# A change to a kernel

A Trainium2 kernel in Tile. Each change is traced through the code before it is run; then its result is given, and at the end why.

## The inputs

From the reference program:

~~~python
kernel_name = 'mk_conv_preact_d2_conv_nchw48_42d280'
~~~

The reference program's inputs, by name, type and shape:

~~~text
x: float32 [1, 48, 256, 256]
L0_conv_w_qkv: float32 [144, 48]
L0_conv_w_dw: float32 [144, 1, 3, 3]
L0_conv_temperature: float32 [8, 1, 1]
L0_conv_w_proj: float32 [48, 48]
L1_conv_Ws: float32 [3, 64, 64]
L1_conv_Hs: float32 [3, 64, 64]
L1_conv_Cs: float32 [3, 48, 48]
~~~

## The kernel

This version passes the check below. Parts that the changes do not touch are left out, as marked.

~~~python
import math
from contextlib import ExitStack
import concourse.bass as bass
import concourse.tile as tile
from concourse import mybir
from concourse._compat import with_exitstack
from concourse.masks import make_identity
F32 = mybir.dt.float32
F32R = mybir.dt.float32r
AF = mybir.ActivationFunctionType
ALU = mybir.AluOpType
AX = mybir.AxisListType
PSUM = bass.MemoryType.PSUM
DRAM = bass.MemoryType.DRAM
C = 48
H = W = 256
HALF = H // 2
P2 = 2 * C
KS = 4
KK = KS * KS
NH = 8
HD = C * KK // NH
NT = (H // KS) * (W // KS)
NBORDER = (H // KS + 2) * (W // KS + 2) - NT
EPS = 1e-5
TMAX = 60.0
CH = 7
CR = 9
HC = 3 * C // NH
NP1 = CH * HC
NZ = NP1 // 3
PX = W // KS
H0 = 2
M0 = H0 * HC
M1 = (NH - H0) * HC
GROUPS = [(0, H0), (H0, NH)]
NOT = 3
TP = 256
T3 = 3
WS = 64
# ... lines 41 to 56 left out
):
    nc = tc.nc
    xc = x.rearrange("b c y x -> (b c) y x")
    oc = out.rearrange("b c y x -> (b c) y x")
    const = ctx.enter_context(tc.tile_pool(name="const", bufs=1))
    dram = ctx.enter_context(tc.tile_pool(name="dram", bufs=1, space=DRAM))
    TR = 2 * CR * KS + (CH - 1) * CR * KS
    CN = CR * PX
    t1 = [dram.tile([(h1 - h0) * HC, TR, W + 2], F32, name=f"t1_{h0}") for h0, h1 in GROUPS]
    qkv = [dram.tile([3, 3, CH, HD, CN + PX], F32, name=f"qkv{h}") for h in range(NH)]
    os_ = dram.tile([NT // TP, C * KK, TP], F32, name="os_")
    x1s = dram.tile([C, H, W], F32, name="x1s")
    ident = const.tile([128, 128], F32, name="ident")
    make_identity(nc, ident)
    ones = const.tile([C, 128], F32, name="ones")
    nc.vector.memset(ones, 1.0)
    tb = const.tile([1, NH], F32, name="tb")
    nc.gpsimd.dma_start(out=tb, in_=temp.rearrange("h a b -> (a b) h"))
    gm = const.tile([P2, P2], F32, name="gm")
    nc.gpsimd.dma_start(out=gm, in_=gmat)
    wq = const.tile([P2, 2 * M0], F32, name="wq")
    nc.vector.memset(wq, 0.0)
    wr = const.tile([64 + C, M1], F32, name="wr")
    wp = const.tile([P2, P2], F32, name="wp")
# ... lines 81 to 90 left out
    dwt = const.tile([NP1, NH, 9], F32, name="dwt")
# ... lines 92 to 96 left out
    nmx = const.tile([128, NH * NT // 128], F32, name="nmx")
    nc.vector.memset(nmx, 0.0)
    mean0 = const.tile([P2, 1], F32, name="mean0")
    rstd0 = const.tile([P2, 1], F32, name="rstd0")
    mean1 = const.tile([P2, 1], F32, name="mean1")
    rstd1 = const.tile([P2, 1], F32, name="rstd1")
    bias = const.tile([128, 2], F32, name="bias")
    same = const.tile([NP1, NP1], F32, name="same")
    nmul = const.tile([NP1, NH], F32, name="nmul")
    nadd = const.tile([NP1, 1], F32, name="nadd")
    nmul3 = const.tile([NP1, NH], F32, name="nmul3")
    def group_stats(st, mean, rstd, pool, pspool, behind=lambda: None):
        mv = pool.tile([P2, 2], F32, name="mv")
        nc.vector.bn_aggr(mv, st.rearrange("p n s -> p (n s)"))
        pm = pspool.tile([P2, 1], F32, name="pm", tag="pstat")
        nc.tensor.matmul(pm, lhsT=gm, rhs=mv[:, 0:1], start=True, stop=True)
        behind()
        nc.vector.tensor_copy(mean, pm)
        d = pool.tile([P2, 1], F32, name="gsd")
        nc.vector.tensor_sub(d, mv[:, 0:1], mean)
        e = pool.tile([P2, 1], F32, name="gse")
        nc.vector.scalar_tensor_tensor(e, d, d, mv[:, 1:2], ALU.mult, ALU.add)
        pv = pspool.tile([P2, 1], F32, name="pv", tag="pstat")
        nc.tensor.matmul(pv, lhsT=gm, rhs=e, start=True, stop=True)
        behind()
        f = pool.tile([P2, 1], F32, name="gsf")
        nc.vector.tensor_scalar_add(f, pv, EPS)
        g = pool.tile([P2, 1], F32, name="gsg")
        nc.scalar.activation(g, f, AF.Sqrt)
        nc.vector.reciprocal(rstd, g)
        return mv, e
    def pointwise(ps, dst, xs, on_vector=False):
        nc.tensor.matmul(ps[: 2 * M0], lhsT=wq, rhs=xs.rearrange("p a b -> p (a b)"), start=True, stop=True)
        src = ps[: 2 * M0].rearrange("p (a b) -> p a b", a=2)
        dst = dst[:, :, 1 : W + 1]
        if on_vector:
            nc.vector.tensor_scalar_add(dst, src, bias[: 2 * M0, 0:1])
        else:
            nc.scalar.activation(dst, src, AF.Identity, bias=bias[: 2 * M0, 0:1])
    def both_halves(t, y, n, base=0):
        return [t[:, base + s * HALF + y : base + s * HALF + y + n, :] for s in range(2)]
    class Strip:
        def __init__(self, j):
            self.j = j
        def load(self):
            self.xs = cv.tile([64 + C, 2, W], F32, name="xs", bufs=3)
            for s, rows in enumerate(both_halves(xc, 2 * self.j, 2)):
                nc.sync.dma_start(out=self.xs[s * 64 : s * 64 + C], in_=rows)
        def run(self, ps):
            self.ot = ots[self.j % len(ots)]
            for s in range(2):
                r = slice(s * 64, s * 64 + C)
                nc.tensor.matmul(
                    ps[:M1, s, :], lhsT=wr[r], rhs=self.xs[r].rearrange("p a b -> p (a b)"), start=True, stop=True
                )
            nc.scalar.activation(
                self.ot[:, :, 1 : W + 1],
                ps[:M1].rearrange("p s (a b) -> p (s a) b", a=2),
                AF.Identity,
                bias=bias[:M1, 1:2],
            )
        def store(self):
            for s, rows in enumerate(both_halves(t1[1], 2 * self.j, 2, base=1)):
                nc.sync.dma_start(out=rows, in_=self.ot[:, 2 * s : 2 * s + 2, :])
    class Depthwise:
        def __init__(self, h, r, pool=None):
            self.h, self.r = h, r
            self.pool, self.bufs = (pool, 4) if pool else (cv, 1)
        def load(self, engs=(nc.sync,)):
            g = [i for i, (h0, h1) in enumerate(GROUPS) if h0 <= self.h < h1][0]
            c0 = (self.h - GROUPS[g][0]) * HC
            self.pad = self.pool.tile([NP1, KS + 2, W + 2], F32, name="pad", bufs=2 * self.bufs)
            rows = t1[g][c0 : c0 + HC, self.r * KS : self.r * KS + CH * CR * KS, :]
            rows = rows.rearrange("(z c) (j y) x -> z j c y x", z=3, j=CH)[:, :, :, : KS + 2, :]
            for z in range(3):
                engs[z % len(engs)].dma_start(out=self.pad[z * NZ : (z + 1) * NZ], in_=rows[z])
        def first(self):
            self.acc = self.pool.tile([NP1, KS, W], F32, name="acc", bufs=2)
            nc.scalar.mul(self.acc, self.pad[:, 0:KS, 0:W], dwt[:, self.h, 0:1])
        def taps_on_tensor(self, diag, ps):
            for i in range(2):
                for tap in range(9):
                    dy, dx = divmod(tap, 3)
                    y = dy + 2 * i
                    nc.tensor.matmul(
                        ps[:, i, :],
                        lhsT=diag[:, tap, :],
                        rhs=self.pad[:, y : y + 2, dx : dx + W],
# ... lines 185 to 188 left out
        def tap(self, tap):
            dy, dx = divmod(tap, 3)
            nc.vector.scalar_tensor_tensor(
                self.acc,
                self.pad[:, dy : dy + KS, dx : dx + W],
                dwt[:, self.h, tap : tap + 1],
                self.acc,
                ALU.mult,
                ALU.add,
            )
        def square(self):
            self.sq = self.pool.tile([NP1, KS, W], F32, name="sq", tag="t4" if self.bufs == 1 else "sq", bufs=self.bufs)
            nc.scalar.activation(self.sq, self.acc, AF.Square)
        def reduce(self):
            self.ss = self.pool.tile([NP1, PX], F32, name="ss", bufs=self.bufs)
            nc.vector.tensor_reduce(self.ss, self.sq.rearrange("p a (x b) -> p x a b", b=KS), AX.XY, ALU.add)
        def norm(self):
            self.pn = one.tile([NP1, PX], F32, name="pn", tag="one")
            nc.tensor.matmul(self.pn, lhsT=same, rhs=self.ss, start=True, stop=True)
        def root(self, on_scalar=False):
            n = self.pool.tile([NP1, PX], F32, name="n", bufs=2)
            nc.vector.tensor_scalar_max(n, self.pn, 1e-24)
            y = self.pool.tile([NP1, PX], F32, name="y", bufs=2)
# ... lines 212 to 220 left out
            z = self.pool.tile([NP1, PX], F32, name="z", bufs=self.bufs)
# ... lines 222 to 230 left out
        def scale(self):
            acc = self.acc.rearrange("p a (x b) -> p a x b", b=KS)
            y = self.y.rearrange("p (u x v) -> p u x v", u=1, v=1).to_broadcast([NP1, KS, PX, KS])
            nc.vector.tensor_tensor(acc, acc, y, ALU.mult)
        def patches(self):
            self.o = self.pool.tile([NP1, KK, PX], F32, name="o", bufs=self.bufs)
            nc.scalar.copy(
                self.o.rearrange("p (a b) x -> p a b x", a=KS), self.acc.rearrange("p a (x b) -> p a b x", b=KS)
            )
        def high(self):
            self.oh = self.pool.tile([NP1, KK, PX], F32R, name="oh", bufs=self.bufs)
            nc.scalar.copy(self.oh, self.o)
        def low(self, eng=nc.vector):
            self.ol = self.pool.tile([NP1, KK, PX], F32R, name="ol", tag="t4", bufs=self.bufs)
            eng.tensor_sub(self.ol, self.o, self.oh.bitcast(F32))
        def store(self, parts=(0, 1, 2), eng=nc.gpsimd):
            px = slice(self.r * PX, (self.r + 1) * PX)
            for i in parts:
                p = slice(2 * NZ, NP1) if i == 2 else slice(0, 2 * NZ)
                eng.dma_start(
                    out=qkv[self.h][i].rearrange("z j (c k) n -> (z j c) k n", k=KK)[p, :, px],
                    in_=(self.o if i == 2 else (self.ol if i else self.oh).bitcast(F32))[p],
                )
    NB = NT // 128
    G = 2
    NM = NT // 512
    def load(to, src, n0, n1, eng=nc.sync):
        n = n0
        while n < n1:
            j = min(n // CN, CH - 1)
            m = min(n1, (j + 1) * CN if j < CH - 1 else NT)
            eng.dma_start(out=to[:, n - n0 : m - n0], in_=src[j, :, n - j * CN : m - j * CN])
            n = m
    def load_keys(kt, h, m, eng=nc.sync):
        col = m * 512, (m + 1) * 512
        k0, k1 = (qkv[h][i, 1] for i in range(2))
        to = kt.bitcast(F32)
        load(to[0:HD, 0, :], k0, *col, eng)
        load(to[HD:128, 0, :], k1[:, 0:32], *col, eng)
        load(to[0:64, 1, :], k1[:, 32:], *col, eng)
        load(to[64:128, 1, :], k1[:, 32:], *col, eng)
    def load_queries(qt, h, g):
        col = g * 256, (g + 1) * 256
        to = qt.bitcast(F32)
        for i in range(2):
            qi = qkv[h][i, 0]
            load(to[0:HD, i, :], qi, *col)
            load(to[HD:128, i, :], qi[:, 0:32], *col)
            load(to[i * 64 : (i + 1) * 64, 2, :], qi[:, 32:], *col)
    def logits(ps, qt, kts, q0, j):
        for i in range(2):
            for r in range(3):
                nc.tensor.matmul(
                    ps[:, i, :],
                    lhsT=qt[:, r, q0 : q0 + 128],
                    rhs=kts[2 * j + i][:, r // 2, :],
                    start=(r == 0),
                    stop=(r == 2),
                )
    def depthwise_all(h):
        rows = [Depthwise(h, r) for r in range(CR + 1)]
        rows[0].load()
        for i, d in enumerate(rows):
            if i < CR:
                rows[i + 1].load()
            d.first()
            for t in range(1, 9):
                d.tap(t)
            for f in (d.square, d.reduce, d.norm, d.root, d.scale, d.patches, d.high, d.low, d.store):
                f()
    def depthwise_first():
        with tc.tile_pool(name="dg", bufs=1) as dg, tc.tile_pool(name="dps", bufs=3, space=PSUM) as dps:
            diag = dg.tile([NP1, 9, NP1], F32, name="diag")
            for t in range(9):
                nc.gpsimd.tensor_scalar_mul(diag[:, t, :], ident[:NP1, :NP1], dwt[:, 0, t : t + 1])
            rows = [Depthwise(0, r, dg) for r in range(CR + 1)]
            on_tensor = [r for r in range(CR + 1) if r % 2 == 0 or r == CR]
            def taps(r):
                if r in on_tensor:
                    rows[r].taps_on_tensor(diag, dps.tile([NP1, 2, 512], F32, name="dps"))
                else:
                    rows[r].first()
                    for t in range(1, 9):
                        rows[r].tap(t)
            for d in rows[:2]:
                d.load((nc.sync, nc.scalar))
            for d in rows[2:6]:
                d.load()
            with tc.manual_schedule(engines={mybir.EngineType.PE}):
                taps(0)
                for i in range(0, CR + 1, 2):
                    if i + 1 not in on_tensor:
                        taps(i + 1)
                    taps(min(i + 2, CR))
                    for d in rows[i + 6 : i + 8]:
                        d.load()
                    for d in rows[i : i + 2]:
                        late = d.r >= CR - 1
                        d.square()
                        d.reduce()
                        d.norm()
                        d.root(on_scalar=True)
                        d.scale()
                        d.patches()
                        d.high()
                        d.store((0,), nc.sync)
                        d.low(nc.vector if late else nc.gpsimd)
                        d.store((1,), nc.sync if late else nc.gpsimd)
                        d.store((2,), nc.gpsimd if late else nc.sync)
    with tc.tile_pool(name="xn", bufs=1) as xnp, tc.tile_pool(name="cst", bufs=1) as cst, tc.tile_pool(
        name="nps", bufs=2, space=PSUM
    ) as nps, tc.tile_pool(name="pw", bufs=4, space=PSUM) as pw:
        zr = cst.tile([128, W + 2], F32, name="zr")
# ... lines 344 to 347 left out
        xr = xnp.tile([P2, HALF, W], F32, name="xr")
        parts = [16] * 7 + [8, 4, 4]
        st0 = cst.tile([P2, HALF * W // 512, 6], F32, name="st0")
# ... lines 351 to 363 left out
        for g, (w, k) in enumerate(((wq, P2), (wr, C))):
            m = w.shape[1]
            pb = nps.tile([128, 1], F32, name="pb0", tag="pstat")
            nc.tensor.matmul(pb[:m], lhsT=w[:k], rhs=mean0[:k], start=True, stop=True)
            nc.vector.tensor_scalar_mul(bias[:m, g : g + 1], pb[:m], -1.0)
        tabs = const.tile([1, 2], F32, name="tabs")
        nc.vector.tensor_reduce(tabs[:, 0:1], tb, AX.X, ALU.max)
        nc.vector.tensor_reduce(tabs[:, 1:2], tb, AX.X, ALU.min, negate=True)
        tlarge = const.tile([1, 1], F32, name="tlarge")
        nc.vector.tensor_reduce(tlarge, tabs, AX.X, ALU.max)
        large = const.tile([1, 1], mybir.dt.int32, name="large")
        nc.vector.tensor_single_scalar(large, tlarge, TMAX, ALU.is_gt)
        pick = cst.tile([2 * CH, NP1], F32, name="pick")
# ... lines 377 to 383 left out
        pk = nps.tile([NP1, NP1], F32, name="pk", bufs=1)
        nc.tensor.matmul(pk, lhsT=pick, rhs=pick, start=True, stop=True)
        nc.vector.tensor_copy(same, pk)
        row = cst.tile([1, NH + 1, NP1], F32, name="row")
# ... lines 388 to 393 left out
        nc.vector.memset(rv[:, :NH, 1], 1.0)
        nc.vector.memset(rv[:, NH, 2], 1.0)
        pr = nps.tile([NP1, NH + 1], F32, name="pr", bufs=1)
        for i in range(NH + 1):
            nc.tensor.matmul(pr[:, i : i + 1], lhsT=row[:, i, :], rhs=ones[0:1, 0:1], start=True, stop=True)
        nc.vector.tensor_copy(nmul, pr[:, :NH])
        nc.vector.tensor_copy(nadd, pr[:, NH : NH + 1])
        nc.vector.tensor_scalar_mul(nmul3, nmul, 0.375)
        OR = 8
        for y in range(0, HALF, OR):
            ot = xnp.tile([2 * M0, OR, W + 2], F32, name="ot0", bufs=4)
            nc.gpsimd.memset(ot[:, :, 0:1], 0.0)
            nc.gpsimd.memset(ot[:, :, W + 1 : W + 2], 0.0)
            for i in range(0, OR, 2):
                ps = pw.tile([128, 512], F32, name="pw")
                pointwise(ps, ot[:, i : i + 2, :], xr[:, y + i : y + i + 2, :], on_vector=(i // 2 % 2 == 1))
            for s, rows in enumerate(both_halves(t1[0], y, OR, base=1)):
                nc.sync.dma_start(out=rows, in_=ot[s * M0 : (s + 1) * M0])
    attention = ExitStack()
    convolution = ExitStack()
    cv = convolution.enter_context(tc.tile_pool(name="cv", bufs=1, side="right"))
    NX = 3
    one = attention.enter_context(tc.tile_pool(name="one", bufs=2, space=PSUM))
    ots = [cv.tile([M1, 4, W + 2], F32, name=f"ot{i}") for i in range(NOT)]
    for t in ots:
        nc.gpsimd.memset(t[:, :, 0:1], 0.0)
        nc.gpsimd.memset(t[:, :, W + 1 : W + 2], 0.0)
    depthwise_first()
    with tc.If(nc.values_load(large) > 0):
        with tc.tile_pool(name="sps", bufs=2, space=PSUM) as sps:
            for j in range(HALF // 2):
                w = Strip(j)
                w.load()
                w.run(sps.tile([128, 2, 512], F32, name="sps"))
                w.store()
        for h in range(1, NH):
            depthwise_all(h)
        with tc.tile_pool(name="mk", bufs=NM) as mk, tc.tile_pool(name="mq", bufs=2) as mq, tc.tile_pool(
            name="mps", bufs=2, space=PSUM
        ) as mps:
            for h in range(NH):
                kts = []
                for m in range(NM):
                    kt = mk.tile([128, 2, 512], F32R, name="mkt")
                    load_keys(kt, h, m)
                    kts.append(kt)
                for nb in range(NB):
                    if nb % 2 == 0:
                        qt = mq.tile([128, 3, 256], F32R, name="mqt")
                        load_queries(qt, h, nb // 2)
                    mx = mq.tile([128, 4], F32, name="mx")
                    for j in range(4):
                        ps = mps.tile([128, 2, 512], F32, name="mps")
                        logits(ps, qt, kts, nb % 2 * 128, j)
                        cut = mq.tile([128, 1024], F32, name="cut")
                        nc.vector.tensor_scalar(
                            cut, ps.rearrange("p a b -> p (a b)"), 1.0, 0.0, ALU.mult, ALU.max, accum_out=mx[:, j : j + 1]
                        )
                    b = h * NB + nb
                    nc.vector.tensor_reduce(nmx[:, b : b + 1], mx, AX.X, ALU.max, negate=True)
    with tc.tile_pool(name="ahead", bufs=2) as ah, tc.tile_pool(name="ae", bufs=3) as ae, tc.tile_pool(
        name="asm", bufs=6
    ) as asm, tc.tile_pool(name="ao", bufs=1) as ao, tc.tile_pool(name="big", bufs=3, space=PSUM) as big:
        NK = 4
        NS = 3
        RP = TP // PX * KS
        NG = NB // G
        keys, queries, values, oaccs = {}, {}, {}, {}
        def load_key(h, m, eng=nc.sync):
            keys[h, m] = ah.tile([128, 2, 512], F32R, name="kt", bufs=14)
            load_keys(keys[h, m], h, m, eng)
        def load_query(h, g):
            queries[h, g] = ah.tile([128, 3, 256], F32R, name="qt", bufs=2)
            load_queries(queries[h, g], h, g)
        def load_value(h, m):
            vt = ah.tile([HD, 4 * 128], F32, name="vt")
            load(vt, qkv[h][2, 2], m * 512, (m + 1) * 512)
            values[h, m] = vt
        def turn(h, m):
            ps = one.tile([128, 4, HD], F32, name="pst", tag="one")
            for i in range(4):
                nc.tensor.transpose(ps[:, i, :], values[h, m][:, i * 128 : (i + 1) * 128], ident[:HD, :HD])
            vT = ah.tile([128, 4, HD], F32, name="vT", bufs=9)
            nc.scalar.copy(vT, ps)
            values[h, m] = vT
        border = ao.tile([128, 1], F32, name="border")
        nc.vector.memset(border, math.log(NBORDER))
        def scores(h, nb, behind=None):
            b = h * NB + nb
            e = ae.tile([128, NT], F32, name="e")
            zs = asm.tile([128, 5], F32, name="zs")
            nc.scalar.activation(zs[:, 4:5], nmx[:, b : b + 1], AF.Exp, bias=border)
            kts = [keys[h, m] for m in range(NM)]
            for j in range(4):
                ps = big.tile([128, 2, 512], F32, name="big")
                logits(ps, queries[h, nb // 2], kts, nb % 2 * 128, j)
                nc.scalar.activation(
                    e[:, j * 1024 : (j + 1) * 1024],
                    ps.rearrange("p a b -> p (a b)"),
                    AF.Exp,
                    bias=nmx[:, b : b + 1],
                    accum_out=zs[:, j : j + 1],
                )
                if j == 0 and behind:
                    behind()
            return h, nb, e, zs
        def normalised(h, nb, e, zs):
            zt = asm.tile([128, 1], F32, name="zt")
            nc.vector.tensor_reduce(zt, zs, AX.X, ALU.add)
            rz = asm.tile([128, 1], F32, name="rz")
            nc.vector.reciprocal(rz, zt)
            vn = asm.tile([128, HD], F32, name="vn")
            nc.vector.tensor_scalar_mul(vn, values[h, nb // 4][:, nb % 4, :], rz)
            return e, vn
        def parts_of(slot):
            q, j = divmod(slot, NS)
            return q * (NS + 1) + j, q * (NS + 1) + NS, j
        def weigh(h, g, blocks, pair):
            ps = big.tile([128, 2, 512], F32, name="big")
# ... lines 513 to 524 left out
            if g == 0:
                oaccs[h, pair] = ao.tile([128, 2, 512], F32, name="oacc", bufs=4)
                nc.vector.tensor_copy(oaccs[h, pair], ps)
                return
            old = oaccs[h, pair]
            if h == NH - 1 and g == NG - 1 and pair == 2:
                oaccs[h, pair] = pe.tile([128, 2, 512], F32, name="last")
            nc.vector.tensor_add(oaccs[h, pair], ps, old)
        def store(h, pair):
            T = 512 // TP
            for u in range(2):
                m, last, j = parts_of(2 * pair + u)
                for p0, p1, n, c in ((0, HD, m, 0), (HD, 128, last, j * 32)):
                    rows = os_[n * T : (n + 1) * T, h * HD + c : h * HD + c + p1 - p0, :]
                    nc.gpsimd.dma_start(
                        out=rows.rearrange("t c n -> c t n"),
                        in_=oaccs[h, pair][p0:p1, u, :].rearrange("c (t n) -> c t n", t=T),
                    )
        load_query(0, 0)
        for m in range(NM):
            load_key(0, m, (nc.scalar, nc.sync, nc.gpsimd)[m % 3])
        for m in range(2):
            load_value(0, m)
            turn(0, m)
        strips = [[Strip(s)] if s < HALF // 2 else [] for s in range(NH * NG * NK + 2)]
        for s in range(2):
            for w in strips[s]:
                w.load()
        with tc.manual_schedule():
            load_query(0, 1)
            block = scores(0, 0)
            for h in range(NH):
                more = h + 1 < NH
                rows = {r: Depthwise(h + 1, r) for r in range(CR + 1)} if more else {}
                for g in range(NG):
                    p, d, n = rows.get(g - 2), rows.get(g - 1), rows.get(g)
                    if not more and g == 0:
                        convolution.close()
                        early = ExitStack()
                        pe = early.enter_context(tc.tile_pool(name="pe", bufs=1, side="right"))
                        xts = [pe.tile([P2, RP, W], F32, name=f"xt{t}") for t in range(NX)]
                    if h == 0 and 0 < g <= 6:
                        load_value(0, g + 1)
                    if more and CR + 2 <= g < CR + 6:
                        for m in range(2):
                            load_value(h + 1, (g - CR - 2) * 2 + m)
                    if more and CR + 3 <= g < CR + 6:
                        for m in range(2):
                            load_key(h + 1, (g - CR - 3) * 2 + m)
                    blocks = [normalised(*block)]
                    block = scores(h, g * G + 1, p and p.norm)
                    if p:
                        p.root()
                    if more and g == NG - 1:
                        load_key(h + 1, 6)
                        load_key(h + 1, 7, nc.gpsimd)
                    if g + 2 < NG:
                        load_query(h, g + 2)
                    elif more:
                        load_query(h + 1, g + 2 - NG)
                    if p:
                        p.scale()
# ... lines 587 to 589 left out
                    second = block
                    if g + 1 < NG:
                        block = scores(h, (g + 1) * G)
                    elif more:
                        block = scores(h + 1, 0)
                    blocks.append(normalised(*second))
                    if d:
                        for t in range(4, 9):
                            d.tap(t)
                    if g == 0 and rows:
                        rows[0].load()
                    if h == 0 and 0 < g <= 6:
                        turn(0, g + 1)
                    if more and CR + 2 <= g < CR + 6:
                        for m in range(2):
                            turn(h + 1, (g - CR - 2) * 2 + m)
                    if p:
                        p.patches()
                        p.store((2,))
                        p.high()
                    if d:
# ... lines 611 to 613 left out
                    for k in range(NK):
                        s = (h * NG + g) * NK + k
                        if k < 3:
                            weigh(h, g, blocks, k)
                            if g == NG - 1:
                                store(h, k)
                        if k == 0 and d:
                            d.reduce()
                        if k == 0 and p:
                            p.low(nc.gpsimd)
                            p.store((0, 1))
                        if s % 2:
                            for w in strips[s - 1] + strips[s]:
                                w.run(big.tile([128, 2, 512], F32, name="big"))
                            for w in strips[s + 1] + strips[s + 2]:
                                w.load()
                        elif s:
                            for w in strips[s - 2] + strips[s - 1]:
                                w.store()
                        if k == 2 and g + 1 in rows:
                            rows[g + 1].load()
                        if not more and 0 < g <= 2 * NX and k in (1, 3):
                            i = (g - 1) * 2 + k // 2
                            t, y = i // 4, i % 4 * (RP // 4)
                            for half in range(2):
                                y0 = half * HALF + t * RP + y
                                nc.sync.dma_start(
                                    out=xts[t][half * C : (half + 1) * C, y : y + RP // 4, :],
                                    in_=xc[:, y0 : y0 + RP // 4, :],
                                )
    attention.close()
    l1c = ctx.enter_context(tc.tile_pool(name="l1c", bufs=1))
    NP = TP
    lx = ctx.enter_context(tc.tile_pool(name="lx", bufs=1))
    HW = WS // 2
    PR = 8
    NPC = HW // PR
    CK = C + 1
    units = [(yw, xh) for yw in range(H // WS) for xh in range(2)]
    pieces = [lx.tile([64 + CK, PR, W], F32, name=f"lxq{i}") for i in range(NPC + 1)]
    for t in pieces:
        nc.vector.memset(t, 1.0)
    def piece(yw, i):
        return pieces[(yw * NPC + i) % len(pieces)]
    def load_piece(yw, i, s, y, n, eng):
        y0 = yw * WS + s * HW + i * PR + y
        eng.dma_start(out=piece(yw, i)[s * 64 : s * 64 + C, y : y + n, :], in_=x1s[:, y0 : y0 + n, :])
    with tc.tile_pool(name="pj", bufs=3) as pj, tc.tile_pool(name="pjs", bufs=1) as pjs, tc.tile_pool(
        name="pps", bufs=3, space=PSUM
    ) as pps, tc.tile_pool(name="pp1", bufs=1, space=PSUM) as pp1:
        st1 = pjs.tile([P2, HALF * W // 512, 6], F32, name="st1")
        ov = os_.rearrange("t (c k) n -> t c k n", k=KK)
        for t in range(HALF // RP):
            ot = pj.tile([P2, KK, NP], F32, name="pot")
            xt = xts[t] if t < NX else pj.tile([P2, RP, W], F32, name="pxt")
# ... lines 669 to 675 left out
            R = RP // np
            for part in range(np):
# ... lines 678 to 680 left out
                for ki in range(KS):
                    ps = pps.tile([P2, KS, n], F32, name="pps")
# ... lines 683 to 698 left out
                for s in range(2):
                    y0 = s * HALF + t * RP + ys.start
                    nc.gpsimd.dma_start(out=x1s[:, y0 : y0 + R, :], in_=xt[s * C : (s + 1) * C, ys])
        for i in range(len(pieces)):
            for s in range(2):
                load_piece(*divmod(i, NPC), s, 0, PR, nc.sync)
        csn = l1c.tile([64 + CK, T3 * C], F32, name="csn")
        nc.gpsimd.memset(csn, 0.0)
        for s in range(2):
            nc.scalar.dma_start(
                out=csn[s * 64 : s * 64 + C].rearrange("c (t d) -> c t d", t=T3), in_=Cs.rearrange("t c d -> c t d")
            )
        at = pjs.tile([C, 64 + CK], F32, name="at")
        nc.gpsimd.memset(at, 0.0)
        for o in (C, 64 + C):
            nc.gpsimd.memset(at[:, o : o + 1], 1.0)
        gm2 = pjs.tile([P2, 64 + CK], F32, name="gm2")
        nc.vector.memset(gm2, 0.0)
        for o in (0, 64):
            nc.vector.tensor_copy(gm2[:, o : o + C], gm[:, 0:C])
        busy = pps.tile([P2, KS, 128], F32, name="pps")
        def occupy(n):
            for _ in range(n):
                nc.tensor.matmul(busy[:, 0:2, :], lhsT=ident[:, :P2], rhs=nmx, start=True, stop=True)
        with tc.manual_schedule(engines={mybir.EngineType.PE}):
            occupy(7)
            mv1, e1 = group_stats(st1, mean1, rstd1, pjs, pp1, lambda: occupy(1))
            pc1 = pp1.tile([64 + CK, 1], F32, name="pc1", tag="pstat")
            nc.tensor.matmul(pc1, lhsT=gm2, rhs=e1, start=True, stop=True)
            occupy(1)
            rstd2 = pjs.tile([64 + CK, 1], F32, name="rstd2")
            nc.vector.tensor_scalar_add(rstd2, pc1, EPS)
            nc.scalar.activation(rstd2, rstd2, AF.Sqrt)
            nc.vector.reciprocal(rstd2, rstd2)
            nc.vector.tensor_scalar_mul(csn, csn, rstd2)
            mcol = pjs.tile([C, 64 + CK], F32, name="mcol")
            nc.vector.tensor_scalar_mul(mcol, at, mean1[0:C])
            pb1 = pp1.tile([64 + CK, T3 * C], F32, name="pb1")
            nc.tensor.matmul(pb1, lhsT=mcol, rhs=csn[0:C], start=True, stop=True)
            occupy(1)
            nc.vector.tensor_sub(csn, csn, pb1)
    early.close()
    with tc.tile_pool(name="lz", bufs=2) as lz, tc.tile_pool(name="lr", bufs=6) as lr, tc.tile_pool(name="ly", bufs=2) as ly, tc.tile_pool(name="ps1", bufs=2, space=PSUM) as ps1, tc.tile_pool(
        name="ps2", bufs=1, space=PSUM
    ) as ps2, tc.tile_pool(name="ps3", bufs=1, space=PSUM) as ps3:
        wsb = lz.tile([128, T3, WS], F32, name="wsb", bufs=1)
        hsb = lz.tile([128, T3, WS], F32, name="hsb", bufs=1)
        for s in range(2):
            r = slice(s * WS, (s + 1) * WS)
            nc.scalar.dma_start(out=wsb[r], in_=Ws.rearrange("t w v -> w t v"))
            nc.scalar.dma_start(out=hsb[r], in_=Hs.rearrange("t h g -> h t g"))
        NQ = 3
        NU = len(units)
        rts, zts, parts = {}, {}, {}
        def load_rows(yw, q, s, c, n, eng):
            if (yw, q) not in rts:
                rts[yw, q] = lr.tile([128, 8, W], F32, name="lrt")
            c0 = s * 24 + q * 8 + c
            eng.dma_start(
                out=rts[yw, q][s * WS : (s + 1) * WS, c : c + n, :],
                in_=x1s[c0 : c0 + n, yw * WS : (yw + 1) * WS, :].rearrange("c y x -> y c x"),
            )
        loads = []
        def rows_later(yw, q):
            if yw < H // WS:
                for s in range(2):
                    for c in (0, 4):
                        loads.append(lambda s=s, c=c: load_rows(yw, q, s, c, 4, nc.scalar))
        def piece_later(n):
            yw, i = divmod(n, NPC)
            if yw < H // WS:
                for s in range(2):
                    for y in range(0, PR, PR // 2):
                        loads.append(lambda s=s, y=y: load_piece(yw, i, s, y, PR // 2, nc.scalar))
        def begin_load():
            if loads:
                loads.pop(0)()
        def over_c(u):
            yw, xh = units[u]
            zt = zts[u] = lz.tile([128, T3 * C, WS], F32, name="lzt")
            zv = zt.rearrange("p k (s y) -> p s y k", s=2)
            for p in range(NPC):
                xq = piece(yw, p)
                for g, (y0, n) in enumerate(((0, 3), (3, 3), (6, 2))):
                    pa = ps1.tile([128, 2, 512], F32, name="pa")
                    for i in range(n):
                        for s in range(2):
                            r = slice(s * 64, s * 64 + CK)
                            nc.tensor.matmul(
                                pa[:, s, i * T3 * C : (i + 1) * T3 * C],
                                lhsT=xq[r, y0 + i, xh * 128 : (xh + 1) * 128],
                                rhs=csn[r],
                                start=True,
                                stop=True,
                            )
                    y = p * PR + y0
                    to, src = zv[:, :, y : y + n, :], pa[:, :, : n * T3 * C].rearrange("p s (y k) -> p s y k", y=n)
                    if (p * 3 + g) % (4 if u else 2) == 1:
                        nc.scalar.copy(to, src)
                    else:
                        nc.vector.tensor_copy(to, src)
                    if xh and g == 2:
                        piece_later(yw * NPC + p + len(pieces))
                    yield
        def over_w(u, q, t):
            end = u == NU - 1
            pb = (ps1 if end else ps2).tile([128, 2, 512], F32, name="pb2", tag="pa" if end else "pb2")
            for n in range(8):
                b, i = divmod(n, 4)
                for s in range(2):
                    for w in range(2):
                        r = slice(w * WS, (w + 1) * WS)
                        nc.tensor.matmul(
                            pb[s * WS : (s + 1) * WS, w, n * WS : (n + 1) * WS],
                            lhsT=zts[u][r, t * C + b * 24 + q * 8 + s * 4 + i, :],
                            rhs=wsb[r, t, :],
                            start=True,
                            stop=True,
                        )
            (nc.vector.tensor_copy if end and t == 1 else nc.scalar.copy)(
                parts[u, q][:, t, :].rearrange("p (n w x) -> p w n x", w=2, x=WS),
                pb.rearrange("p w (n x) -> p w n x", x=WS),
            )
        def over_h(u, q):
            pc = ps3.tile([128, 2, 512], F32, name="pc")
            for t in range(T3):
                for b in range(2):
                    for s in range(2):
                        r = slice(s * WS, (s + 1) * WS)
                        nc.tensor.matmul(
                            pc[b * WS : (b + 1) * WS, s, :],
                            lhsT=hsb[r, t, :],
                            rhs=parts[u, q][r, t, b * 512 : (b + 1) * 512],
                            start=(t == 0),
                            stop=(t == T3 - 1),
                        )
            residual(u, q, pc)
        def residual(u, q, pc):
# ... lines 837 to 845 left out
            for s in range(2):
                c0 = s * 24 + q * 8
                nc.gpsimd.dma_start(
                    out=oc[c0 : c0 + 8, yw * WS : (yw + 1) * WS, cols].rearrange("c y x -> y c x"),
                    in_=rt[s * WS : (s + 1) * WS, :, cols],
                )
        with tc.manual_schedule():
            for s in range(2):
                load_rows(0, 0, s, 0, 8, nc.sync)
            for q in range(1, NQ):
                rows_later(0, q)
            for _ in over_c(0):
                pass
            late = None
            for u in range(NU):
                yw, xh = units[u]
                ahead = over_c(u + 1) if u + 1 < NU else iter(())
                for q in range(NQ):
                    if xh == 1:
                        rows_later(yw + 1, q)
                    parts[u, q] = ly.tile([128, T3, 1024], F32, name="lyt")
                    for t in range(T3):
                        over_w(u, q, t)
                        begin_load()
                        if t < 2:
                            for _ in range(2):
                                next(ahead, None)
                                begin_load()
                        elif late:
                            over_h(*late)
                    late = u, q
            over_h(*late)
def kernel(**inputs):
    import numpy as _np
    import concourse.bacc as _bacc
    from concourse.bass_utils import run_bass_kernel_spmd as _run
    chan = _np.arange(P2) % C
    half = _np.arange(P2) // C
    gmat = (chan[:, None] // 3 == chan[None, :] // 3).astype(_np.float32) / _np.float32(6)
    hmat = (
        (half[:, None] == half[None, :]) & (chan[:, None] // 6 == chan[None, :] // 6)
    ).astype(_np.float32)
    chead = (chan[:, None] // 6 == _np.arange(NH)[None, :]).astype(_np.float32)
    given = [
        ("x", _np.asarray(inputs["x"])),
# ... lines 891 to 903 left out
    for name, a in given:
        a = _np.ascontiguousarray(a)
        arrays[f"in_{name}_dram"] = a
        args.append(nc.dram_tensor(f"in_{name}_dram", a.shape, mybir.dt.from_np(a.dtype), kind="ExternalInput").ap())
    args.append(nc.dram_tensor("out_0_dram", (1, C, H, W), F32, kind="ExternalOutput").ap())
# ... lines 909 to 913 left out
~~~

## The check

Each version is built for the chip and then run in the instruction-level simulator with its race detector on. The run must end, and the outputs must be finite and agree with the reference within bounds. A version can fail by a data race, a semaphore race, a deadlock, NaN or inf, wrong values, a read of memory that it has not written, or a refusal by the build. The simulator fills memory that was never written with NaN and refuses most reads of bytes that still belong to an earlier tile. Tile gives a tile its slot at its first write; tiles of one tag take their slots in the order in which the code first writes them, while other ready work may be reordered; a deadlock over slots is found when the kernel is built. The race detector takes semaphore waits and drains, with what follows from them, as order. Queue order serves between TensorE's matmuls and transposes, except in the row-tile case below; on another engine it does not order a compute instruction's write after an earlier compute instruction's read, whatever the distance. It also counts as data races, when nothing orders them, two engines on one PSUM bank and 32-partition quadrant, reads included; two matmuls from different row tiles of one tiling mode into one bank and quadrant; and two Pool instructions in which different Q7 cores both read or both write the same 16 partitions, the cores being counted from each operand's start partition. A wait on an engine's compute instruction covers its earlier compute instructions. Most reads of SBUF or PSUM bytes last written under another tensor's name are refused, padding included.

## Change 1, to the kernel above

~~~diff
--- before.py
+++ after.py
@@ -34,7 +34,8 @@
 M0 = H0 * HC
 M1 = (NH - H0) * HC
 GROUPS = [(0, H0), (H0, NH)]
-NOT = 3
+NOT = 2
+SR = 4
 TP = 256
 T3 = 3
 WS = 64
@@ -139,25 +140,31 @@
         def __init__(self, j):
             self.j = j
         def load(self):
-            self.xs = cv.tile([64 + C, 2, W], F32, name="xs", bufs=3)
-            for s, rows in enumerate(both_halves(xc, 2 * self.j, 2)):
+            self.xs = cv.tile([64 + C, SR, W], F32, name="xs", bufs=2)
+            for s, rows in enumerate(both_halves(xc, SR * self.j, SR)):
                 nc.sync.dma_start(out=self.xs[s * 64 : s * 64 + C], in_=rows)
-        def run(self, ps):
+        def run(self, pool):
             self.ot = ots[self.j % len(ots)]
-            for s in range(2):
-                r = slice(s * 64, s * 64 + C)
-                nc.tensor.matmul(
-                    ps[:M1, s, :], lhsT=wr[r], rhs=self.xs[r].rearrange("p a b -> p (a b)"), start=True, stop=True
+            for i in range(0, SR, 2):
+                ps = pool.tile([128, 2, 512], F32, name="big")
+                for s in range(2):
+                    r = slice(s * 64, s * 64 + C)
+                    nc.tensor.matmul(
+                        ps[:M1, s, :],
+                        lhsT=wr[r],
+                        rhs=self.xs[r, i : i + 2, :].rearrange("p a b -> p (a b)"),
+                        start=True,
+                        stop=True,
+                    )
+                nc.scalar.activation(
+                    self.ot[:, :, i : i + 2, 1 : W + 1],
+                    ps[:M1].rearrange("p s (a b) -> p s a b", a=2),
+                    AF.Identity,
+                    bias=bias[:M1, 1:2],
                 )
-            nc.scalar.activation(
-                self.ot[:, :, 1 : W + 1],
-                ps[:M1].rearrange("p s (a b) -> p (s a) b", a=2),
-                AF.Identity,
-                bias=bias[:M1, 1:2],
-            )
         def store(self):
-            for s, rows in enumerate(both_halves(t1[1], 2 * self.j, 2, base=1)):
-                nc.sync.dma_start(out=rows, in_=self.ot[:, 2 * s : 2 * s + 2, :])
+            for s, rows in enumerate(both_halves(t1[1], SR * self.j, SR, base=1)):
+                nc.gpsimd.dma_start(out=rows, in_=self.ot[:, s])
     class Depthwise:
         def __init__(self, h, r, pool=None):
             self.h, self.r = h, r
@@ -414,17 +421,17 @@
     cv = convolution.enter_context(tc.tile_pool(name="cv", bufs=1, side="right"))
     NX = 3
     one = attention.enter_context(tc.tile_pool(name="one", bufs=2, space=PSUM))
-    ots = [cv.tile([M1, 4, W + 2], F32, name=f"ot{i}") for i in range(NOT)]
+    ots = [cv.tile([M1, 2, SR, W + 2], F32, name=f"ot{i}") for i in range(NOT)]
     for t in ots:
-        nc.gpsimd.memset(t[:, :, 0:1], 0.0)
-        nc.gpsimd.memset(t[:, :, W + 1 : W + 2], 0.0)
+        nc.gpsimd.memset(t[:, :, :, 0:1], 0.0)
+        nc.gpsimd.memset(t[:, :, :, W + 1 : W + 2], 0.0)
     depthwise_first()
     with tc.If(nc.values_load(large) > 0):
         with tc.tile_pool(name="sps", bufs=2, space=PSUM) as sps:
-            for j in range(HALF // 2):
+            for j in range(HALF // SR):
                 w = Strip(j)
                 w.load()
-                w.run(sps.tile([128, 2, 512], F32, name="sps"))
+                w.run(sps)
                 w.store()
         for h in range(1, NH):
             depthwise_all(h)
@@ -456,6 +463,7 @@
     ) as asm, tc.tile_pool(name="ao", bufs=1) as ao, tc.tile_pool(name="big", bufs=3, space=PSUM) as big:
         NK = 4
         NS = 3
+        LOADS = (1, 2, 4, 5, 7, 8)
         RP = TP // PX * KS
         NG = NB // G
         keys, queries, values, oaccs = {}, {}, {}, {}
@@ -473,7 +481,7 @@
             ps = one.tile([128, 4, HD], F32, name="pst", tag="one")
             for i in range(4):
                 nc.tensor.transpose(ps[:, i, :], values[h, m][:, i * 128 : (i + 1) * 128], ident[:HD, :HD])
-            vT = ah.tile([128, 4, HD], F32, name="vT", bufs=9)
+            vT = ah.tile([128, 4, HD], F32, name="vT", bufs=8)
             nc.scalar.copy(vT, ps)
             values[h, m] = vT
         border = ao.tile([128, 1], F32, name="border")
@@ -546,10 +554,8 @@
         for m in range(2):
             load_value(0, m)
             turn(0, m)
-        strips = [[Strip(s)] if s < HALF // 2 else [] for s in range(NH * NG * NK + 2)]
-        for s in range(2):
-            for w in strips[s]:
-                w.load()
+        strips = [Strip(j) for j in range(HALF // SR)]
+        strips[0].load()
         with tc.manual_schedule():
             load_query(0, 1)
             block = scores(0, 0)
@@ -563,8 +569,8 @@
                         early = ExitStack()
                         pe = early.enter_context(tc.tile_pool(name="pe", bufs=1, side="right"))
                         xts = [pe.tile([P2, RP, W], F32, name=f"xt{t}") for t in range(NX)]
-                    if h == 0 and 0 < g <= 6:
-                        load_value(0, g + 1)
+                    if h == 0 and g in LOADS:
+                        load_value(0, 2 + LOADS.index(g))
                     if more and CR + 2 <= g < CR + 6:
                         for m in range(2):
                             load_value(h + 1, (g - CR - 2) * 2 + m)
@@ -598,8 +604,8 @@
                             d.tap(t)
                     if g == 0 and rows:
                         rows[0].load()
-                    if h == 0 and 0 < g <= 6:
-                        turn(0, g + 1)
+                    if h == 0 and g - 2 in LOADS:
+                        turn(0, 2 + LOADS.index(g - 2))
                     if more and CR + 2 <= g < CR + 6:
                         for m in range(2):
                             turn(h + 1, (g - CR - 2) * 2 + m)
@@ -622,14 +628,12 @@
                         if k == 0 and p:
                             p.low(nc.gpsimd)
                             p.store((0, 1))
-                        if s % 2:
-                            for w in strips[s - 1] + strips[s]:
-                                w.run(big.tile([128, 2, 512], F32, name="big"))
-                            for w in strips[s + 1] + strips[s + 2]:
-                                w.load()
-                        elif s:
-                            for w in strips[s - 2] + strips[s - 1]:
-                                w.store()
+                        if s % 2 and s // 2 < len(strips):
+                            strips[s // 2].run(big)
+                            if s // 2 + 1 < len(strips):
+                                strips[s // 2 + 1].load()
+                        elif s % 2 == 0 and 0 < s // 2 <= len(strips):
+                            strips[s // 2 - 1].store()
                         if k == 2 and g + 1 in rows:
                             rows[g + 1].load()
                         if not more and 0 < g <= 2 * NX and k in (1, 3):
@@ -717,15 +721,20 @@
         for o in (0, 64):
             nc.vector.tensor_copy(gm2[:, o : o + C], gm[:, 0:C])
         busy = pps.tile([P2, KS, 128], F32, name="pps")
-        def occupy(n):
-            for _ in range(n):
-                nc.tensor.matmul(busy[:, 0:2, :], lhsT=ident[:, :P2], rhs=nmx, start=True, stop=True)
+        def occupy(rhs):
+            n = rhs.free_size()
+            nc.tensor.matmul(
+                busy.rearrange("p k n -> p (k n)")[:, :n], lhsT=ident[: rhs.shape[0], :P2], rhs=rhs, start=True, stop=True
+            )
         with tc.manual_schedule(engines={mybir.EngineType.PE}):
-            occupy(7)
-            mv1, e1 = group_stats(st1, mean1, rstd1, pjs, pp1, lambda: occupy(1))
+            for ki in range(0, KS, 2):
+                occupy(xt[:, ys.start + ki : ys.stop : KS, :])
+            for i in range(0, 4, 2):
+                occupy(st1[:, : HALF * W // 512 - 3 + i, :])
+            mv1, e1 = group_stats(st1, mean1, rstd1, pjs, pp1, lambda: occupy(nmx))
             pc1 = pp1.tile([64 + CK, 1], F32, name="pc1", tag="pstat")
             nc.tensor.matmul(pc1, lhsT=gm2, rhs=e1, start=True, stop=True)
-            occupy(1)
+            occupy(nmx)
             rstd2 = pjs.tile([64 + CK, 1], F32, name="rstd2")
             nc.vector.tensor_scalar_add(rstd2, pc1, EPS)
             nc.scalar.activation(rstd2, rstd2, AF.Sqrt)
@@ -735,7 +744,7 @@
             nc.vector.tensor_scalar_mul(mcol, at, mean1[0:C])
             pb1 = pp1.tile([64 + CK, T3 * C], F32, name="pb1")
             nc.tensor.matmul(pb1, lhsT=mcol, rhs=csn[0:C], start=True, stop=True)
-            occupy(1)
+            occupy(nmx)
             nc.vector.tensor_sub(csn, csn, pb1)
     early.close()
     with tc.tile_pool(name="lz", bufs=2) as lz, tc.tile_pool(name="lr", bufs=6) as lr, tc.tile_pool(name="ly", bufs=2) as ly, tc.tile_pool(name="ps1", bufs=2, space=PSUM) as ps1, tc.tile_pool(
@@ -759,19 +768,23 @@
                 in_=x1s[c0 : c0 + n, yw * WS : (yw + 1) * WS, :].rearrange("c y x -> y c x"),
             )
         loads = []
+        turns = dram.tile([1, 256], F32, name="turns")
+        taken = []
         def rows_later(yw, q):
             if yw < H // WS:
                 for s in range(2):
                     for c in (0, 4):
-                        loads.append(lambda s=s, c=c: load_rows(yw, q, s, c, 4, nc.scalar))
+                        loads.append(lambda s=s, c=c: load_rows(yw, q, s, c, 4, nc.sync))
         def piece_later(n):
             yw, i = divmod(n, NPC)
             if yw < H // WS:
                 for s in range(2):
                     for y in range(0, PR, PR // 2):
-                        loads.append(lambda s=s, y=y: load_piece(yw, i, s, y, PR // 2, nc.scalar))
-        def begin_load():
-            if loads:
+                        loads.append(lambda s=s, y=y: load_piece(yw, i, s, y, PR // 2, nc.sync))
+        def begin_load(behind):
+            if loads and behind is not None:
+                n = len(taken)
+                taken.append(nc.sync.dma_start(out=turns[:, n : n + 1], in_=behind))
                 loads.pop(0)()
         def over_c(u):
             yw, xh = units[u]
@@ -793,13 +806,11 @@
                             )
                     y = p * PR + y0
                     to, src = zv[:, :, y : y + n, :], pa[:, :, : n * T3 * C].rearrange("p s (y k) -> p s y k", y=n)
-                    if (p * 3 + g) % (4 if u else 2) == 1:
-                        nc.scalar.copy(to, src)
-                    else:
-                        nc.vector.tensor_copy(to, src)
+                    copy = nc.scalar.copy if (p * 3 + g) % (4 if u else 2) == 1 else nc.vector.tensor_copy
+                    copy(to.rearrange("p s y k -> p s k y"), src.rearrange("p s y k -> p s k y"))
                     if xh and g == 2:
                         piece_later(yw * NPC + p + len(pieces))
-                    yield
+                    yield zt[0:1, 0, y : y + 1]
         def over_w(u, q, t):
             end = u == NU - 1
             pb = (ps1 if end else ps2).tile([128, 2, 512], F32, name="pb2", tag="pa" if end else "pb2")
@@ -866,11 +877,10 @@
                     parts[u, q] = ly.tile([128, T3, 1024], F32, name="lyt")
                     for t in range(T3):
                         over_w(u, q, t)
-                        begin_load()
+                        begin_load(parts[u, q][0:1, t, 0:1])
                         if t < 2:
                             for _ in range(2):
-                                next(ahead, None)
-                                begin_load()
+                                begin_load(next(ahead, None))
                         elif late:
                             over_h(*late)
                     late = u, q
~~~

### Trace

1. Hunks in order.
- Constants: `NOT` 3 to 2, new `SR = 4`.
- `Strip`: `xs` becomes `[112, 4, 256]` with 2 slots. `run` takes a pool and draws two `big` tiles per strip. Stores move to the Pool queue.
- `ots`: two tiles `[108, 2, 4, 258]`, with their border memsets.
- `If` body: `HALF // SR` = 32 strips, tag `big` in pool `sps`.
- `LOADS = (1, 2, 4, 5, 7, 8)`: new trips for head 0's `load_value` and `turn`.
- `vT`: `bufs=9` becomes `bufs=8`.
- Strip list: 32 strips, run at odd `s`, stored at the next even `s`.
- `occupy(rhs)`: matmuls on `xt`, `st1`, `nmx` into `busy`.
- Tail: DRAM tile `turns`, loads on sync behind a tiny DMA, copies with swapped axes, `over_c` yields an AP.

2. Strip shapes. `xs[r, i : i + 2, :]` gives 2·256 = 512 columns into `ps[:M1, s, :]`, one 2 KiB bank. The two matmuls of different row bases (0 and 64) go to s = 0 and s = 1, which are different banks, so no two row tiles share a bank. The activation output `self.ot[:, :, i : i + 2, 1 : W + 1]` has sizes 108, 2, 2, 256, and the source has the same. `self.ot[:, s]` is `[108, 4, 258]` and matches four rows of `t1[1]`. Rows covered are 4·j to 4·j+3 for j = 0..31, which is 128 per half, as before. Columns 0 and 257 are zeroed by the memsets before the loop. Nothing is left unwritten here.

3. Strip order. s = 1 runs strip 0 and loads strip 1; s = 2 stores strip 0; s = 3 runs strip 1; s = 63 runs strip 31 and skips the load; s = 64 stores strip 31. Is `t1[1]` complete before head 2 needs it? s = 64 is h = 1, g = 0 (`s = (h * NG + g) * NK + k`, NG = 16), and `rows[0].load()` for head 2 stands just before the k loop of that trip. That load uses r = 0, and its j = 6 block spans rows 216..221; both halves of t1 were written in strips j ≤ 31. Row 221 is half 1, row 93 minus the base of 1, hence image row 220, strip (220 − 128)//4 = 23, stored at s = 48. The last rows are read only by a high r, loaded after s = 64. This closes.

4. Space. Growth: `xs` 8192 − 6144 = +2048; `ots` 16512 − 12384 = +4128; `vT` −1536; net +4640 bytes per partition. Printed tiles: cv is 8192 + 16512 + 12384 (`pad`) + 8192 (`acc`) + 4096 (`t4`) + 256 + 1024 + 256 + 8192 (`o`, `oh`) = 59104. Pool `ah` is 57344 + 6144 + 4096 + 12288 = 79872; `ae` 49152; `asm` about 2880; `ao` 16416; const about 4712. The sum is about 212136. The Trainium skill's SBUF page gives about 208 KiB usable, so the margin is about 700 before the unseen lines of `root` and of the constants. Those lines are not printed, so this stays an open risk and no finding.

5. Is eight `vT` slots enough? `vT` gets its slot at its first write, `nc.scalar.copy(vT, ps)` in `turn`. Each head has NM = 4096/512 = 8 such tiles, and `normalised` reads them with `values[h, nb // 4]`. At trip g the blocks are nb = 2g and 2g+1, so tile m is read at g = 2m and 2m+1. Tile 7 is read at g = 14 and 15.

6. First trips, head 0. Tiles 0 and 1 are turned before the loop. LOADS index 0: loaded at g = 1, turned at g = 3 as tile 2, read first at g = 4. Tile 3: turned at g = 4, read at 6. Tile 4: 6 and 8. Tile 5: 7 and 10. Tile 6: 9 and 12. Tile 7: 10 and 14. Every turn precedes its reader, and eight tiles fill eight slots. The `vt` tag has two slots, and at most two loads are outstanding before a turn (g = 2: tiles 2 and 3). No block here.

7. Turn-over to head 1. `if more and CR + 2 <= g < CR + 6` with CR = 9 means g = 11, 12, 13, 14, turning (1, 0)(1, 1), then (1, 2)(1, 3), then (1, 4)(1, 5), then (1, 6)(1, 7). At g = 11 tiles (0, 0) and (0, 1) are long finished. At g = 13 tiles (0, 4) and (0, 5) ended at g = 9 and 11. At g = 14 tile (1, 6) takes the slot of (0, 6), whose last read is nb = 27, at g = 13.

8. Then `turn(1, 7)` at g = 14. Live are (1, 0) to (1, 6), seven tiles, first read in head 1, and (0, 7), still to be read by `normalised` for nb = 30 and 31 at g = 15. That is eight tiles in eight slots, and the ninth tile has none. With `bufs=9` the extra slot was exactly this one.

9. Can (0, 7) be released without the blocked copy passing first? The reader for nb = 31 is `blocks.append(normalised(*second))` at g = 15; it needs `zs` from `block = scores(h, g * G + 1, p and p.norm)` at g = 15. Those `zs` come from `nc.scalar.activation(... AF.Exp ... accum_out=...)` on ScalarE. The block sits under `with tc.manual_schedule():`, so ScalarE takes them in code order, after the copy of `turn(1, 7)` at g = 14; the skill's PSUM page states that ScalarE's queue is strict FIFO. So the copy waits for the VectorE read of (0, 7), that read waits for the Exp of nb = 31, and the Exp stands behind the copy: a cycle. It needs no particular timing, and slots are settled at build.

10. Remaining places. `occupy(xt[:, ys.start + ki : ys.stop : KS, :])`: `np` and `ys` of the last `t` are in left-out lines. If R = 8 it is two rows, 512 columns; larger R would exceed a bank; this cannot be read off. `st1` slices give 61·6 = 366 and 63·6 = 378 columns, inside 512.

11. Tail. `turns` has 256 columns; queued loads number 8 + 36 + 44 = 88, so it suffices. `zt[0:1, 0, y : y + 1]` lies in the s = 0 part just copied, so it is written under that name. The swapped axes keep three free dimensions on both sides with equal sizes. No fault shows.

12. Weighing: the slot cycle of `vT` is certain on every schedule that keeps manual order, and it appears first at h = 0, g = 14. A space refusal or an over-wide `occupy` is only possible and rests on unseen lines. The forecast is a deadlock found when the kernel is built, over the eight `vT` slots.

Verdict before the run: it deadlocks (chance of passing: 5 in 100).

### Result

The version deadlocked.

~~~text
DeadlockException: Deadlock detected!
Tile vT_19104 (needed by I-19105, InstTensorCopy from kernel.py::485) is waiting for a slot of tag 'vT' (without tag= or offset=, a tile's tag is its name) of pool 'ahead' (bufs=8); all of that tag's slots are held by vT_18256, vT_18472, vT_18479, vT_18684, vT_18691, vT_18891, vT_18898, vT_19097.
Tile kt_19227 (needed by I-19228, InstDMACopy from kernel.py::269) is waiting for a slot of tag 'kt' (without tag= or offset=, a tile's tag is its name) of pool 'ahead' (bufs=14); all of that tag's slots are held by kt_15873, kt_15878, kt_15887, kt_15896, kt_15905, kt_15914, kt_15923, kt_15932, kt_18576, kt_18581, kt_18779, kt_18788, kt_18985, kt_18994.
Tile big_19179 (needed by I-19180, InstMatmult from kernel.py::152) is waiting for a slot of tag 'big' (without tag= or offset=, a tile's tag is its name) of pool 'big' (bufs=3); all of that tag's slots are held by big_19144, big_19148, big_19175.
If the tiles on a line above must be live at the same time, raise bufs= for their tag or give some of them another tag.
  line 919, in kernel: with tile.TileContext(nc) as tc:
~~~

## Trying a fix

Steps 8 and 9 found it: `vT_19104` is tile (1, 7), `vT_18256` is (0, 7), and the seven later holders are (1, 0) to (1, 6). The `kt` and `big` lines follow from it. Turning tile 7 after the last `normalised` avoids 1536 more bytes.

~~~diff
--- before.py
+++ after.py
@@ -608,6 +608,8 @@
                         turn(0, 2 + LOADS.index(g - 2))
                     if more and CR + 2 <= g < CR + 6:
-                        for m in range(2):
+                        for m in range(1 if g == CR + 5 else 2):
                             turn(h + 1, (g - CR - 2) * 2 + m)
+                    if more and g == NG - 1:
+                        turn(h + 1, NM - 1)
                     if p:
                         p.patches()
~~~

At g = 15 the copy of tile 7 stands after the Exp and `normalised` of nb = 31, so the slot of (h, 7) frees without it. Its `vt` slot is held one trip longer, and the next `load_value` comes at g = 11 of the following head. SBUF space stays as in the change. What remains open is the total of step 4 and the width of `occupy` on `xt`, both resting on left-out lines; a pass is likelier. Chance of passing: 83 in 100.

The patched version passed the check.

The run confirms the cure in the check; the patched version was not run on a chip. The patch removes the cycle. The manual order now also puts the turn of tile 7 behind `scores(h + 1, 0)`, which slot reuse does not need. It gives up one trip of lead for tile 7, which keeps its `vt` slot until g = 15. Restoring `bufs=9` would also break the cycle, but step 4's sum would become 213672 bytes, above its about 208 KiB. The try left the doubts about left-out lines open and guessed at none.

## Why change 1 failed

When all of a tag's `bufs` slots are held, its next tile waits until one of them is released, and a slot is released only after its tile's last access, here its last reader; the message states the wait. Under `manual_schedule` that reader must therefore not depend on work that stands behind the waiting write on the same engine. Before the change, the ninth slot let the write at g = 14 go ahead without that reader.

On a chip. The build stops while the instructions are being ordered, so no program exists and nothing reaches a chip.

The trace in hindsight. The forecast was right, and steps 8 and 9 decided it. One detail of step 3 is incomplete: for r = 0 the latest strip comes from j = 3, not j = 6. Rows 108 to 113 of `t1[1]` reach image row 112, strip 28, stored at s = 58. That is still before s = 64, so its conclusion holds. Strip 31, stored at s = 64, also holds the last rows of half 0, and r = 3 already reads row 125 of `t1[1]` through j = 3; that load stands at s = 74, after the store. The space total of step 4 and the `occupy` width of step 10 rested on left-out lines; the patched version keeps every tile size and the same `occupy` calls and passes, so neither was a fault.

To carry over. When a change lowers `bufs` of a tag whose tiles are prefetched across a loop turn-over, count the live tiles at each first write of a prefetched tile, old ones still to be read included. Then check whether the read that frees a slot waits on work that the manual order puts behind the blocked write.
